# A change to a kernel

A Trainium2 kernel in Tile. Each change is traced through the code before it is run; then its result is given, and at the end why.

## The inputs

From the reference program:

~~~python
kernel_name = 'mk_adaln_attn_ffn_d2_seqx_r4_6bc801'
~~~

The reference program's inputs, by name, type and shape:

~~~text
x: float32 [2, 1024, 256]
itok_B_0_6: int32 [2]
itok_B_0_7: int32 [2]
itok_Sx32_0_1023: int32 [1024, 32]
condB_uprev: float32 [2]
itok_B_0_8: int32 [2]
mask_SxS_bk0: bool [1024, 1024]
mask_Sx32_bk1: bool [1024, 32]
L0_cond_down_w: float32 [8, 256, 128]
L0_cond_down_b: float32 [8, 128]
L0_cond_up_w: float32 [8, 128, 256]
L0_cond_up_b: float32 [8, 256]
L0_cond_ln_g: float32 [8, 256]
L0_cond_ln_b: float32 [8, 256]
L0_attn_key: float32 [4, 256, 256]
L0_attn_value: float32 [4, 256, 256]
L0_attn_time_maa_x: float32 [256]
L0_attn_time_maa_w: float32 [256]
L0_attn_time_maa_k: float32 [256]
L0_attn_time_maa_v: float32 [256]
L0_attn_time_maa_r: float32 [256]
L0_attn_time_maa_w1: float32 [256, 128]
L0_attn_time_maa_w2: float32 [4, 32, 256]
L0_attn_time_decay: float32 [256]
L0_attn_time_decay_w1: float32 [256, 64]
L0_attn_time_decay_w2: float32 [64, 256]
L0_attn_time_faaaa: float32 [4, 64]
L0_attn_W_r: float32 [256, 256]
L0_attn_W_k: float32 [256, 256]
L0_attn_W_v: float32 [256, 256]
L0_attn_W_o: float32 [256, 256]
L0_attn_ln_w: float32 [256]
L0_attn_ln_b: float32 [256]
L0_cond2_W1: float32 [256, 1024]
L0_cond2_b1: float32 [1024]
L0_cond2_W2: float32 [1024, 192]
L0_cond2_b2: float32 [192]
L0_cond2_We: float32 [8, 1024, 64]
L0_cond2_be: float32 [8, 64]
L0_ffn_Wg: float32 [256, 8]
L0_ffn_W1: float32 [8, 256, 1024]
L0_ffn_b1: float32 [8, 1024]
L0_ffn_W2: float32 [8, 1024, 256]
L0_ffn_b2: float32 [8, 256]
L1_cond_Wq: float32 [256, 256]
L1_cond_bq: float32 [256]
L1_cond_Wk: float32 [256, 256]
L1_cond_bk: float32 [256]
L1_cond_Wv: float32 [256, 256]
L1_cond_bv: float32 [256]
L1_cond_Wo: float32 [256, 256]
L1_cond_bo: float32 [256]
L1_attn_Wq: float32 [256, 16, 64]
L1_attn_Wk: float32 [256, 16, 64]
L1_attn_Wv: float32 [256, 16, 64]
L1_attn_Wo: float32 [16, 64, 256]
L1_cond2_W1: float32 [10, 256, 64]
L1_cond2_b1: float32 [10, 64]
L1_cond2_W2: float32 [10, 64, 256]
L1_cond2_b2: float32 [10, 256]
L1_cond2_gamma: float32 [10, 256]
L1_cond2_beta: float32 [10, 256]
L1_ffn_W_r: float32 [256, 256]
L1_ffn_W_k: float32 [256, 256]
L1_ffn_W_v: float32 [256, 256]
L1_ffn_mu_r: float32 [256]
L1_ffn_mu_k: float32 [256]
~~~

## The kernel

This version passes the check below. Parts that the changes do not touch are left out, as marked.

~~~python
from contextlib import ExitStack
import concourse.bass as bass
import concourse.tile as tile
from concourse import mybir
from concourse.ap import dram_disjoint_views
from concourse.masks import make_identity
from concourse._compat import with_exitstack
F32 = mybir.dt.float32
I32 = mybir.dt.int32
U8 = mybir.dt.uint8
AF = mybir.ActivationFunctionType
ALU = mybir.AluOpType
AX = mybir.AxisListType
PSUM = bass.MemoryType.PSUM
DRAM = bass.MemoryType.DRAM
P = 128
B = 2
S = 1024
T = B * S
C = 256
CK = 512
NCK = T // CK
NBLK = T // P
E = 8
CAP = 512
NSLOT = E * CAP
NEAR = 256
BIG = 1.0e30
ROW = C + 16
VEC_W = dict(
# ... lines 31 to 33 left out
VEC_AT = {}
# ... lines 35 to 38 left out
NVEC = _at
def cols(widths):
    at, out = 0, {}
    for n, w in widths:
        out[n] = (at, at + w)
        at += w
    return out, at
WA, NWA = cols([("w1", 256), ("r", 512), ("k", 512), ("v", 512), ("o", 512), ("dw1", 256), ("w2", 256), ("dw2", 256)])
W1C, NW1C = cols([("q", 512), ("k", 512), ("v", 512), ("o", 512)])
W1A, NW1A = cols([("q", 2048), ("k", 2048), ("v", 2048), ("o", 2048)])
WF, NWF = cols([("r", 512), ("k", 512), ("v", 512), ("g", 16)])
D0, ND0 = cols([("wd", 256), ("wu", 256), ("bd", 1), ("bu", 2), ("g", 2), ("b", 2)])
D2, ND2 = cols([("w1", 256), ("w2", 256), ("b1", 1), ("b2", 2), ("g", 2), ("b", 2)])
def tiles(tc, **how):
    return tc.tile_pool(reuse_waits="tile", **how)
class Ctx:
    def vec(self, name, i=0, n=1):
        a, _ = VEC_AT[name]
        return self.vecs[:, a + i : a + i + n]
def staggered(items, *steps):
    for i in range(len(items) + len(steps) - 1):
        for j, step in enumerate(steps):
            if 0 <= i - j < len(items):
                step(items[i - j])
def part(t, table, name, c=None):
    a, b = table[name]
    v = t[:, a:b]
    return v if c is None else v.rearrange("p (c n) -> p c n", c=c)
def setup(k, ctx):
    nc, tc, ins = k.nc, k.tc, k.ins
    cp = ctx.enter_context(tiles(tc, name="const", bufs=1))
    k.vecs = cp.tile([P, NVEC], F32, name="vecs")
    nc.sync.dma_start(out=k.vecs, in_=ins["vecs"])
    k.ident = cp.tile([P, P], F32, name="ident")
    make_identity(nc, k.ident)
    k.avg = cp.tile([P, P], F32, name="avg")
    nc.vector.memset(k.avg, 1.0 / C)
    k.sel64 = cp.tile([P, 2], F32, name="sel64")
# ... lines 77 to 79 left out
    k.ones = cp.tile([P, P], F32, name="ones")
    nc.vector.memset(k.ones, 1.0)
    k.eps = {}
    for n, e in (("ln", 1e-5), ("gn", 0.00064)):
        k.eps[n] = cp.tile([P, 1], F32, name=f"eps_{n}")
        nc.vector.memset(k.eps[n], e)
def load_adapter0(k, pool):
    nc, ins = k.nc, k.ins
    k.d0 = []
    for b in range(B):
        i = nc.sync.value_load(ins["ids"][0:1, b : b + 1], min_val=0, max_val=7)
        t = pool.tile([P, ND0], F32, name=f"d0_{b}")
        nc.sync.dma_start(out=t, in_=ins["d0"][bass.ds(i, 1)].rearrange("o p f -> p (o f)"))
        k.d0.append(t)
def load_attn0(k, pool, raw):
    k.wa = pool.tile([P, NWA], F32, name="wa")
    k.nc.sync.dma_start(out=k.wa, in_=k.ins["wa"])
    lvl = raw.tile([P, 6, P // 4], U8, name="lvl")
    k.nc.sync.dma_start(out=lvl, in_=k.ins["lvl"])
    k.lvl = pool.tile([P, 6, 2 * S // P, P // 4], U8, name="lvls")
    k.nc.gpsimd.tensor_copy(k.lvl, lvl.unsqueeze(2).to_broadcast([P, 6, 2 * S // P, P // 4]))
def load_cond2_0(k, pool):
    nc, ins = k.nc, k.ins
    k.c2w1 = pool.tile([P, 2, 1024], F32, name="c2w1")
    nc.sync.dma_start(out=k.c2w1, in_=ins["c2w1"])
    k.c2w2, k.c2b2 = [], []
    for b in range(B):
        i = nc.sync.value_load(ins["ids"][0:1, 2 + b : 3 + b], min_val=0, max_val=7)
        w = pool.tile([P, 8, C], F32, name=f"c2w2_{b}")
        nc.sync.dma_start(out=w[:, :, 0:192], in_=ins["c2w2"])
        nc.sync.dma_start(out=w[:, :, 192:256], in_=ins["c2we"][bass.ds(i, 1)].rearrange("o p k f -> p (o k) f"))
        v = pool.tile([P, 2], F32, name=f"c2b2_{b}")
# ... lines 112 to 116 left out
def load_late(k, pool):
    nc, ins = k.nc, k.ins
    k.wf = pool.tile([P, NWF], F32, name="wf")
    nc.sync.dma_start(out=k.wf, in_=ins["wf"])
    k.d2 = []
    for b in range(B):
        i = nc.sync.value_load(ins["ids"][0:1, 4 + b : 5 + b], min_val=0, max_val=9)
        t = pool.tile([P, ND2], F32, name=f"d2_{b}")
        nc.sync.dma_start(out=t, in_=ins["d2"][bass.ds(i, 1)].rearrange("o p f -> p (o f)"))
        k.d2.append(t)
def centre_weights(k, sp, pp, packed, table, n_wu, n_bu):
    nc = k.nc
    for t in packed:
        wu, bu = (part(t, table, n) for n in (n_wu, n_bu))
        m = sp.tile([P, 2], F32, name="cwm")
# ... lines 132 to 134 left out
        pb = pp.tile([P, CK], F32, name="nv")
# ... lines 136 to 139 left out
def inverse_root(k, sp, var, eps):
    std = sp.tile(list(var.shape), F32, name="nstd")
    k.nc.scalar.activation(std, var, AF.Sqrt, bias=k.eps[eps])
    rs = sp.tile(list(var.shape), F32, name="nrs")
    k.nc.vector.reciprocal(rs, std)
    return rs
def adapter_steps(k, sp, pp, x, ch, dst, tables, names, hid):
    nc = k.nc
    packed, table = tables
    n_wd, n_wu, n_bd, n_bu = names
    b, t0 = ch // 2, ch * CK
    ts = slice(t0, t0 + CK)
    nb = CK // P
    wd = part(packed[b], table, n_wd, 2)
    wu, bd, bu, g, bb = (part(packed[b], table, n) for n in (n_wu, n_bd, n_bu, "g", "b"))
    both = sp.tile([P, CK], F32, name="both")
    nc.gpsimd.tensor_add(both, x[:, 0, ts], x[:, 1, ts])
    pz = pp.tile([P, CK], F32, name="ad", bufs=2)
    for c in range(2):
        nc.tensor.matmul(pz, lhsT=wd[:, c, :], rhs=x[:, c, ts], start=c == 0, stop=c == 1)
    z = sp.tile([P, CK], F32, name="z")
    nc.scalar.activation(z, pz, AF.Relu, bias=bd)
    pm = pp.tile([P, CK], F32, name="ad", bufs=2)
    nc.tensor.matmul(pm, lhsT=k.avg, rhs=both, start=True, stop=True)
    y = sp.tile([P, 2, CK], F32, name="y")
    for c in range(2):
        nc.vector.tensor_sub(y[:, c, :], x[:, c, ts], pm)
    yield
    py = [pp.tile([P, CK], F32, name="ad", bufs=2) for c in range(2)]
    for c in range(2):
        hs = slice(0, hid) if hid == P else slice(c * hid, (c + 1) * hid)
        nc.tensor.matmul(py[c], lhsT=wu[hs, c * P : (c + 1) * P], rhs=z[hs], start=True, stop=True)
    for c in range(2):
        nc.vector.scalar_tensor_tensor(y[:, c, :], py[c], bu[:, c : c + 1], y[:, c, :], ALU.add, ALU.add)
    sq = sp.tile([P, 2, CK], F32, name="nsq")
    nc.scalar.activation(sq, y, AF.Square)
    both = sp.tile([P, CK], F32, name="both")
    nc.gpsimd.tensor_add(both, sq[:, 0, :], sq[:, 1, :])
    yield
    pv = pp.tile([P, nb], F32, name="nv")
    for j in range(nb):
        nc.tensor.matmul(
            pv[:, j : j + 1], lhsT=both[:, j * P : (j + 1) * P], rhs=k.avg[:, 0:1], start=True, stop=True
        )
    rs = inverse_root(k, sp, pv, "ln")
    yield
    pb = pp.tile([P, CK], F32, name="ad", bufs=2)
    for j in range(nb):
        nc.tensor.matmul(
            pb[:, j * P : (j + 1) * P], lhsT=rs[:, j : j + 1].to_broadcast([P, P]), rhs=k.ident, start=True, stop=True
        )
    for c in range(2):
        t = sp.tile([P, CK], F32, name="t")
        nc.vector.scalar_tensor_tensor(t, y[:, c, :], g[:, c : c + 1], pb, ALU.mult, ALU.mult)
        nc.scalar.activation(dst[:, c, :], t, AF.Identity, bias=bb[:, c : c + 1])
    yield
def adapted(k, sp, pp, x, it, tables, names, hid):
    q = it["q"] = sp.tile([P, 2, CK + 1], F32, name="q", bufs=2)
    if it["ch"] % 2:
        k.nc.vector.tensor_copy(q[:, :, 0:1], it["prev"]["q"][:, :, CK : CK + 1])
    else:
        k.nc.vector.memset(q[:, :, 0:1], 0.0)
    yield from adapter_steps(k, sp, pp, x, it["ch"], q[:, :, 1:], tables, names, hid)
def together(order, **steps):
    for i in order:
        if i in steps:
            next(steps[i])
def tmix_in(k, x, r, kk, w, v):
    nc, tc = k.nc, k.tc
    wa = k.wa
    w1 = part(wa, WA, "w1", 2)
    W = {n: part(wa, WA, n, 2) for n in "rkv"}
# ... lines 212 to 218 left out
    ):
        centre_weights(k, sp, ap, k.d0, D0, "wu", "bu")
        def bank(i, shape=(P, CK)):
            return pp.tile(list(shape), F32, name=f"f{i}")
        def adapt(it):
            return adapted(k, sp, ap, x, it, (k.d0, D0), ("wd", "wu", "bd", "bu"), P)
        def mix(it):
            cur = it["q"][:, :, 1:]
            xx = sp.tile([P, 2, CK], F32, name="xx", bufs=2)
            nc.vector.tensor_sub(xx, it["q"][:, :, 0:CK], cur)
            xm = sp.tile([P, 2, CK], F32, name="xm")
            for c in range(2):
                nc.vector.scalar_tensor_tensor(
                    xm[:, c, :], xx[:, c, :], k.vec("maa_x", c), cur[:, c, :], ALU.mult, ALU.add
                )
            pm = ap.tile([P, CK], F32, name="pa")
            for c in range(2):
                nc.tensor.matmul(pm, lhsT=w1[:, c, :], rhs=xm[:, c, :], start=c == 0, stop=c == 1)
            m = sp.tile([P, CK], F32, name="m")
            nc.scalar.activation(m, pm, AF.Tanh)
            mixed = it["mixed"] = {n: sp.tile([P, 2, CK], F32, name=f"x{n}", bufs=2) for n in "wkvr"}
            yield
            for c in range(2):
                pf = [bank(f) for f in range(4)]
                for f in range(4):
                    fs = slice(f * 32, f * 32 + 32)
                    nc.tensor.matmul(pf[f], lhsT=w2[fs, c * P : (c + 1) * P], rhs=m[fs, :], start=True, stop=True)
                for f, n in enumerate("wkvr"):
                    t = mixed[n][:, c, :]
                    nc.vector.scalar_tensor_tensor(t, pf[f], k.vec(f"maa_{n}", c), xx[:, c, :], ALU.add, ALU.mult)
                    nc.gpsimd.tensor_add(t, t, cur[:, c, :])
                yield
        def project(it):
# ... lines 252 to 256 left out
            dd = sp.tile([P, CK], F32, name="dd")
# ... lines 258 to 272 left out
            for c in range(2):
                e = sp.tile([P, CK], F32, name="ew", bufs=2)
# ... lines 275 to 291 left out
        def centre_values():
            wv = part(wa, WA, "v").rearrange("p (g d) -> p g d", d=64)
            mean = sp.tile([P, 8], F32, name="wvm")
            nc.vector.reduce_sum(mean, wv, axis=AX.X)
            nc.vector.tensor_scalar_mul(mean, mean, 1.0 / 64)
            nc.vector.tensor_sub(wv, wv, mean.unsqueeze(2).to_broadcast([P, 8, 64]))
        its = [dict(ch=ch) for ch in range(NCK)]
        for i in range(NCK + 2):
            steps = {}
            if i == 1:
                centre_values()
            for n, at, step in (("a", i, adapt), ("m", i - 1, mix), ("p", i - 2, project)):
                if 0 <= at < NCK:
                    its[at]["prev"] = its[at - 1]
                    steps[n] = step(its[at])
            together("apmpapmppaamppp", **steps)
def wkv(k, r, kk, w, v, y, x):
    nc, tc = k.nc, k.tc
    NC = S // P
    M = NC - 1
    H = P // 2
# ... lines 313 to 316 left out
    ):
        eye = ap.tile([P, H], F32, name="eye")
        nc.vector.tensor_add(eye, k.ident[:, 0:H], k.ident[:, H:P])
        A = [ap.tile([P, 2, 2, NC, P], F32, name=f"A{b}") for b in range(B)]
# ... lines 321 to 323 left out
        def bank(pp, shape):
            return pp.tile(shape, F32, name="sc", bufs=4)
        def diagonal(pp, b, ru):
            for c in range(2):
                ps = [bank(pp, [P, NC, H]) for par in range(2)]
                for ck in range(NC):
                    for half in range(2):
                        ts = slice(ck * P + half * H, ck * P + (half + 1) * H)
                        for par in range(2):
                            nc.tensor.matmul(
                                ps[par][halves[half], ck, :],
                                lhsT=kk[b][halves[par], c, ts],
                                rhs=ru[halves[par], c, ts],
# ... lines 337 to 339 left out
                for par in range(2):
                    nc.vector.tensor_mul(A[b][:, par, c, :, 0:H], ps[par], eye.unsqueeze(1).to_broadcast([P, NC, H]))
        def level(pp, b, l):
            h = 1 << l
            ps = [bank(pp, [P, 2, NC, H // 2]) for par in range(2)]
            for c in range(2):
                for ck in range(NC):
                    for half in range(2):
                        ts = slice(ck * P + half * H, ck * P + (half + 1) * H)
                        for par in range(2):
                            rv = r[b][halves[par], c, ts].rearrange("p (n two h) -> p n two h", two=2, h=h)
                            nc.tensor.matmul(
                                ps[par][halves[half], c, ck, :],
                                lhsT=kk[b][halves[par], c, ts],
                                rhs=rv[:, :, 1, :],
# ... lines 355 to 357 left out
            for par in range(2):
                dv = A[b][:, par, :, :, 0:H].rearrange("p c n t -> p (c n) t")
                dv = dv.rearrange("p g (n two h) -> p g n two h", two=2, h=h)[:, :, :, 1, :]
                pv = ps[par].rearrange("p c n t -> p (c n) t").rearrange("p g (n h) -> p g n h", h=h)
                if h < 16:
                    m = k.lvl[:, l].rearrange("p g (n h) -> p g n h", h=h)
# ... lines 364 to 370 left out
        def decay(sp, b, l):
            h = 1 << l
            n = 2 * S // (2 * h)
            t2 = tot[b].rearrange("p (n two) -> p n two", two=2)
            kv = kk[b].rearrange("p c (n two h) -> p (c n) two h", two=2, h=h)
            rv = r[b].rearrange("p c (n two h) -> p (c n) two h", two=2, h=h)
            nc.gpsimd.tensor_mul(kv[:, :, 0, :], kv[:, :, 0, :], t2[:, :, 1].unsqueeze(2).to_broadcast([P, n, h]))
            nc.vector.tensor_mul(rv[:, :, 1, :], rv[:, :, 1, :], t2[:, :, 0].unsqueeze(2).to_broadcast([P, n, h]))
            nt = sp.tile([P, n], F32, name=f"tot{l}", bufs=2)
            nc.vector.tensor_mul(nt, t2[:, :, 0], t2[:, :, 1])
            tot[b] = nt
        def last(pp, b):
            for c in range(2):
                ps = [bank(pp, [P, NC, H]) for par in range(2)]
                for ck in range(NC):
                    for par in range(2):
                        nc.tensor.matmul(
                            ps[par][halves[0], ck, :],
                            lhsT=kk[b][halves[par], c, ck * P : ck * P + H],
                            rhs=r[b][halves[par], c, ck * P + H : (ck + 1) * P],
# ... lines 391 to 396 left out
        def states(sp, b):
            kt = sp.tile([P, NC, C], F32, name="kt", bufs=1)
            for n in range(0, M, 2):
                e = min(n + 2, M)
                pk = qp.tile([P, 2, C], F32, name="pk")
# ... lines 402 to 407 left out
            td = sp.tile([P, 2, H, M], F32, name="td")
# ... lines 409 to 413 left out
            pd = sp.tile([P, 2, H, M], F32, name="pd", bufs=1)
            for c in range(2):
                pu = qp.tile([P, NC, H], F32, name="pu")
# ... lines 417 to 427 left out
            st = sp.tile([P, 2, H, M], F32, name="st")
# ... lines 429 to 431 left out
        def output(sp, b, st, n):
            py = [qp.tile([P, 2, 2, 2, H], F32, name=f"py{half}") for half in range(2)]
# ... lines 434 to 459 left out
            for a in range(2):
                t = sp.tile([P, 2, 2, H], F32, name="half")
                nc.scalar.copy(t, py[0][:, :, :, a])
                nc.vector.tensor_add(yv[:, :, :, a], t, py[1][:, :, :, 1 - a])
        with tiles(tc, name="wks", bufs=2) as sp, tiles(tc, name="wkp", bufs=1, space=PSUM) as pp:
            for b in range(B):
                ru = sp.tile([P, 2, S], F32, name="ru")
# ... lines 467 to 494 left out
def tmix_out(k, sp, pp, y, x, ch):
# ... lines 496 to 499 left out
    sq = sp.tile([P, 2, CK], F32, name="nsq")
    nc.scalar.activation(sq, y[:, :, ts], AF.Square)
    pv = pp.tile([P, nb * 4], F32, name="nv")
# ... lines 503 to 508 left out
    l = sp.tile([P, nb * 4, 64], F32, name="nl")
    nc.vector.tensor_copy(l, rs.unsqueeze(2).to_broadcast([P, nb * 4, 64]))
    yn = sp.tile([P, 2, CK], F32, name="yn", bufs=2)
    for c in range(2):
        pb = pp.tile([P, CK], F32, name="nb")
# ... lines 514 to 525 left out
    for c in range(2):
        po = pp.tile([P, CK], F32, name="pw", bufs=2)
# ... lines 528 to 532 left out
def cond2_0(k, x, o, choose, place):
# ... lines 534 to 538 left out
    ):
        end = len(C2CK) - 1
        for ch, (b0, nb) in enumerate(C2CK):
# ... lines 542 to 544 left out
            h = sp.tile([P, 8, CK], F32, name="h")
            for m in range(8):
                ph = pp.tile([P, CK], F32, name="ph")
# ... lines 548 to 554 left out
            for c in range(2):
                po = qp.tile([P, CK], F32, name="po")
# ... lines 557 to 569 left out
def to_tokens(k, pp, src, blk, name):
    nc = k.nc
    pt = pp.tile([P, C], F32, name=name)
    for c in range(2):
        nc.tensor.transpose(pt[:, c * P : (c + 1) * P], src[:, c, blk * P : (blk + 1) * P], k.ident)
    return pt
class Route:
    def __init__(self, k, c2, xs, rp, rt, pp, qp):
# ... lines 578 to 581 left out
        self.ct = rt.tile([P, NBLK, ROW], F32, name="ct")
        self.L = rt.tile([P, NBLK, E], F32, name="L")
        self.top = rt.tile([P, NBLK], F32, name="top")
        self.oh = [rt.tile([P, n, 2, E], F32, name=f"oh{ch}") for ch, (_, n) in enumerate(C2CK)]
        self.cum = rt.tile([P, NBLK, E], F32, name="cum")
        self.at = rt.tile([P, NBLK, 2], F32, name="at")
        self.kept = rt.tile([P, NBLK, 2], F32, name="kept")
        self.si = rt.tile([P, NBLK, 2], I32, name="si")
        self.run = rt.tile([P, 1, 2, E], F32, name="run", bufs=2)
        nc.vector.memset(self.run, 0.0)
        self.tri = tri = rt.tile([P, P], F32, name="tri")
# ... lines 593 to 596 left out
        def iota(name, shape, pattern, base, channel):
            t = rt.tile(shape, F32, name=name)
            nc.gpsimd.iota(
                t, pattern=pattern, base=base, channel_multiplier=channel, allow_small_or_imprecise_dtypes=True
            )
            return t
# ... lines 603 to 611 left out
    def choose(self, ch):
# ... lines 613 to 618 left out
        pl = self.pp.tile([P, CK // P, E], F32, name="pl")[:, 0:nb]
# ... lines 620 to 625 left out
        L = left = self.L[:, bs]
# ... lines 627 to 629 left out
        for kk in range(2):
            if kk == 0:
                mx = self.top[:, bs]
            else:
                mx = self.rt.tile([P, CK // P], F32, name="mx", bufs=2)[:, 0:nb]
            nc.vector.reduce_max(mx, left, axis=AX.X)
            cand = self.rt.tile([P, CK // P, E], F32, name="cand", bufs=2)[:, 0:nb]
            nc.vector.tensor_tensor(cand, left, mx.unsqueeze(2).to_broadcast(N3), ALU.is_equal)
            nc.vector.scalar_tensor_tensor(cand, cand, -16.0, self.ie[:, 0:nb], ALU.mult, ALU.add)
            first = self.rt.tile([P, CK // P], F32, name="first", bufs=2)[:, 0:nb]
# ... lines 640 to 642 left out
            if kk == 0:
                left = self.rt.tile([P, CK // P, E], F32, name="left", bufs=2)[:, 0:nb]
                nc.vector.scalar_tensor_tensor(left, o, -BIG, L, ALU.mult, ALU.add)
    def place(self, ch):
# ... lines 647 to 652 left out
        cum = self.pp.tile(N4, F32, name="pc")[:, 0:nb]
# ... lines 654 to 661 left out
        keep = self.rt.tile(N4, F32, name="keep", bufs=2)[:, 0:nb]
        nc.vector.scalar_tensor_tensor(keep, cum, float(CAP), oh, ALU.is_le, ALU.mult)
        slot = self.rt.tile(N4, F32, name="slots", bufs=2)[:, 0:nb]
# ... lines 665 to 667 left out
        at, kept = self.at[:, bs], self.kept[:, bs]
        nc.vector.reduce_sum(kept, keep, axis=AX.X)
        nc.vector.reduce_sum(at, slot, axis=AX.X)
        q = self.rt.tile([P, CK // P, 2], F32, name="q", bufs=2)[:, 0:nb]
# ... lines 672 to 682 left out
        run = self.rt.tile([P, 1, 2, E], F32, name="run", bufs=2)
# ... lines 684 to 686 left out
    def finish(self):
# ... lines 688 to 690 left out
        pc = self.pp.tile([P, CK // P, 2, E], F32, name="pc")
        nc.tensor.matmul(pc[:, 0, 0], lhsT=k.ones, rhs=self.run[:, 0, 0], start=True, stop=True)
        c1 = rt.tile([P, E], F32, name="c1")
        nc.vector.tensor_copy(c1, pc[:, 0, 0])
        k.more = rp.tile([P, E, CAP // P], F32, name="more")
# ... lines 696 to 701 left out
        k.cw = rp.tile([P, 2, NBLK], F32, name="cw")
        def bc(t):
            return t.unsqueeze(2).to_broadcast(N3)
        def tile3(name):
            return rt.tile(N3, F32, name=name)
        def tile2(name):
            return rt.tile([P, NBLK], F32, name=name)
# ... lines 709 to 730 left out
        for ch, (b0, nb) in enumerate(C2CK):
# ... lines 732 to 739 left out
def load_counts(k, pool):
    nc, ins = k.nc, k.ins
    k.idx = pool.tile([P, 8, 32], F32, name="idx")
    with tiles(k.tc, name="ldc", bufs=1) as lp:
        ii = lp.tile([P, 8, 32], I32, name="ii")
        nc.sync.dma_start(out=ii, in_=ins["idx"].rearrange("(q p) j -> p q j", p=P))
        mm = lp.tile([P, 8, 32], U8, name="mm")
        nc.sync.dma_start(out=mm, in_=ins["idxm"].rearrange("(q p) j -> p q j", p=P))
        mf = lp.tile([P, 8, 32], F32, name="mf")
# ... lines 749 to 752 left out
    k.lc = pool.tile([P, 8, NEAR], F32, name="lc")
    k.iok = pool.tile([P, S], F32, name="iok")
    nc.gpsimd.iota(k.iok, pattern=[[1, S]], base=0, channel_multiplier=0, allow_small_or_imprecise_dtypes=True)
def count_keys(k, sp, n, qb):
    nc = k.nc
    key = k.iok[:, 0 : n.shape[-1]]
    nc.vector.tensor_scalar(n, key, k.idx[:, qb, 0:1], None, ALU.is_equal)
    for j in range(1, 32):
        nc.vector.scalar_tensor_tensor(n, key, k.idx[:, qb, j : j + 1], n, ALU.is_equal, ALU.add)
    none = sp.tile([P, n.shape[-1]], F32, name="none")
    nc.vector.tensor_scalar(none, n, 0.0, -BIG, ALU.is_equal, ALU.mult)
    nc.vector.tensor_scalar_max(n, n, 1.0)
    nc.scalar.activation(n, n, AF.Ln)
    nc.vector.tensor_add(n, n, none)
def load_expert(k, wp, e):
    nc, ins = k.nc, k.ins
    w1 = wp.tile([P, 2, 1024], F32, name="w1")
    nc.sync.dma_start(out=w1, in_=ins["mw1"][e])
    w2 = wp.tile([P, 8, C], F32, name="w2")
    nc.sync.dma_start(out=w2, in_=ins["mw2"][e])
    return w1, w2
def moe(k, xs, ys, wp, loaded):
# ... lines 775 to 779 left out
    ):
        b2 = cp.tile([P, E * C], F32, name="b2")
        nc.sync.dma_start(out=b2, in_=ins["mb2"].to_broadcast([P, E * C]))
        rows = dram_disjoint_views(ys[:], E * 4)
        own = cp.tile([P, E, 4], F32, name="own")
# ... lines 785 to 787 left out
        for e in range(E):
            w1, w2 = loaded[e]
            xe, more = (sp.tile([P, 4, ROW], F32, name=n) for n in ("xe", "more"))
# ... lines 791 to 797 left out
            empty = sp.tile([P, 4], F32, name="empty")
            nc.vector.scalar_tensor_tensor(empty, no, 0.0, own[:, e], ALU.is_equal, ALU.mult)
            to = sp.tile([P, 4], F32, name="to")
            nc.vector.scalar_tensor_tensor(to, k.more[:, e], float(T), no, ALU.mult, ALU.add)
            row = sp.tile([P, 4], I32, name="row")
            nc.vector.scalar_tensor_tensor(row, to, -1.0, empty, ALU.add, ALU.add)
            xt = sp.tile([P, 2, CAP], F32, name="xt")
            for c in range(2):
                pt = pp.tile([P, CAP], F32, name="pt")
# ... lines 807 to 809 left out
            h = sp.tile([P, 8, CAP], F32, name="h")
            for m in range(8):
                ph = pp.tile([P, CAP], F32, name="ph")
# ... lines 813 to 817 left out
            ye = sp.tile([P, 4, C], F32, name="ye")
            for j in range(4):
                po = pp.tile([P, C], F32, name="po")
# ... lines 821 to 834 left out
def combine(k, x, ys):
    nc, tc = k.nc, k.tc
    with tiles(tc, name="mog", bufs=2) as gp, tiles(tc, name="moq", bufs=2, space=PSUM) as pp:
        for b4 in range(NCK):
            po = [pp.tile([P, CK], F32, name=f"po{c}") for c in range(2)]
            g = [gp.tile([P, 4, C], F32, name=f"g{kk}", bufs=4) for kk in range(2)]
# ... lines 841 to 843 left out
            for j in range(4):
                blk = b4 * 4 + j
                o = gp.tile([P, C], F32, name="o", bufs=4)
# ... lines 847 to 853 left out
def load_cond1(k, pool):
    nc, ins = k.nc, k.ins
    k.w1c = pool.tile([P, NW1C], F32, name="w1c")
    k.bk = pool.tile([P, 4], F32, name="bk")
# ... lines 858 to 863 left out
    u = pool.tile([P, B], F32, name="up")
    nc.sync.dma_start(out=u, in_=ins["up"].to_broadcast([P, B]))
    lam = pool.tile([P, B], F32, name="lam")
    nc.scalar.activation(lam, u, AF.Exp, scale=-5.0)
    nc.vector.tensor_scalar_mul(lam, lam, 10.0)
    k.sel = pool.tile([P, B], F32, name="sel")
    nc.vector.tensor_scalar(k.sel, lam, 1.0, None, ALU.is_ge)
    k.coef = pool.tile([P, B], F32, name="coef")
# ... lines 872 to 874 left out
    k.far = pool.tile([1, B + 1], I32, name="isfar")
def find_far(k, sp, pp):
    nc = k.nc
    far = sp.tile([P, B + 1], F32, name="far")
    nc.vector.reduce_max(far[:, 2:3], k.idx.rearrange("p q j -> p (q j)"), axis=AX.X)
    nc.vector.tensor_scalar(far[:, 2:3], far[:, 2:3], float(NEAR), None, ALU.is_ge)
    nc.vector.tensor_scalar(far[:, 0:2], k.sel, 1.0, None, ALU.is_lt)
    nc.vector.tensor_scalar_add(far[:, 0:2], far[:, 0:2], far[:, 2:3])
    nc.vector.tensor_add(far[:, 2:3], far[:, 0:1], far[:, 1:2])
    pf = pp.tile([1, B + 1], F32, name="pv")
    nc.tensor.matmul(pf, lhsT=k.ones[:, 0:1], rhs=far, start=True, stop=True)
    nc.vector.tensor_copy(k.far, pf)
def cond1_project(k, x, b, pp, qT, kT, v, keys):
# ... lines 888 to 891 left out
    for t0 in range(0, S, CK):
        for m in range(2):
            for dst, w, end in ((qT, wq, S), (kT, wk, keys)):
# ... lines 895 to 897 left out
                pq = pp.tile([P, CK], F32, name="pq")
# ... lines 899 to 915 left out
    for j in range(0, keys // P, 2):
        pv = pp.tile([P, 2, C], F32, name="pv")
# ... lines 918 to 927 left out
def cond1_divide(k, sp, bank, aU, aT, qs):
    nc = k.nc
    a = sp.tile([P, 16, 16], F32, name="a")
    def divide():
        pa = bank([P, 4, P])
        for g in range(4):
            nc.tensor.transpose(pa[:, g, :], aU[g], k.ident)
        p4 = pa.rearrange("p g (r d) -> p (g r) d", d=32)
        rd = sp.tile([P, 16], F32, name="rd")
        nc.vector.reciprocal(rd, p4[:, :, 16])
        nc.vector.tensor_mul(a, p4[:, :, 0:16], rd.unsqueeze(2).to_broadcast([P, 16, 16]))
    def back():
        pb = bank([P, 4, P])
        a2 = a.rearrange("p h d -> p (h d)")
        for c in range(2):
            nc.tensor.transpose(pb[:, c, :], a2[:, c * P : (c + 1) * P], k.ident)
        for c in range(2):
            nc.vector.tensor_scalar_add(aT[:, c, qs], pb[:, c, :], k.vec("bv", c))
    return [divide, back]
def cond1_output(k, b, o, aT, bank, halves=(0, 1)):
    nc = k.nc
    wo = part(k.w1c, W1C, "o", 2)
    def step(half, c):
        ts = slice(b * S + half * CK, b * S + (half + 1) * CK)
        ls = slice(half * CK, (half + 1) * CK)
        po = bank([P, CK])
        for i in range(2):
            nc.tensor.matmul(po, lhsT=wo[:, i, c * P : (c + 1) * P], rhs=aT[:, i, ls], start=i == 0, stop=i == 1)
        nc.scalar.activation(o[:, c, ts], po, AF.Identity, bias=k.vec("bo", c))
    return [lambda half=half, c=c: step(half, c) for half in halves for c in range(2)]
def cond1_near(k, x, o, ys):
    nc, tc = k.nc, k.tc
    nkb = NEAR // P
    with tiles(tc, name="l1r", bufs=2) as rp:
        its = []
        with tiles(tc, name="l1a", bufs=2, space=PSUM) as pp:
            combine(k, x, ys)
            find_far(k, rp, pp)
            for b in range(B):
                qT = rp.tile([P, 2, S], F32, name="qT")
                kT = rp.tile([P, 4, NEAR], F32, name="kT")
                v = rp.tile([P, nkb, 16, 32], F32, name="v")
                aT = rp.tile([P, 2, S], F32, name="aT")
# ... lines 971 to 975 left out
        ):
            def scores(it):
                b, q0, g = it["at"]
                it["ps"] = [pp.tile([P, 2, NEAR], F32, name=f"ps{i}") for i in range(4)]
# ... lines 980 to 990 left out
            def weights(it, half):
                b, q0, g = it["at"]
                for i in (2 * half, 2 * half + 1):
                    pe = sp.tile([P, 2, NEAR], F32, name="pe", bufs=10)
                    for j in range(2):
                        nm = sp.tile([P, 1], F32, name="nm", bufs=4)
# ... lines 997 to 1008 left out
            def turn(it, half):
                ptps = []
                for i in (2 * half, 2 * half + 1):
                    ptp = pp.tile([P, nkb, 2, P], F32, name="ptp", bufs=2)
                    for j in range(2):
                        for kb in range(nkb):
                            nc.tensor.transpose(ptp[:, kb, j, :], it["pe"][i][:, j, kb * P : (kb + 1) * P], k.ident)
                    ptps.append(ptp)
                for copy, ptp in zip((nc.vector.tensor_copy, nc.scalar.copy), ptps):
                    pt = sp.tile([P, nkb, 2, P], F32, name="pt", bufs=8)
                    copy(pt, ptp)
                    it.setdefault("pt", []).append(pt)
# ... lines 1021 to 1023 left out
            def bank(shape):
                spare.append(spare.pop(0))
                return pp.tile(shape, F32, name=spare[-1])
            def values(it):
# ... lines 1028 to 1031 left out
                if g == 0:
                    state["aU"] = sp.tile([P, 4, 2, P], F32, name="aU")
                aU = state["aU"]
                po = pp.tile([P, 2, P], F32, name="po")
# ... lines 1036 to 1069 left out
def cond1_any(k, x, o, b):
    tc = k.tc
    with tiles(tc, name="l1r", bufs=1) as rp:
        qT = rp.tile([P, 2, S], F32, name="qT")
        kT = rp.tile([P, 4, S], F32, name="kT")
        v = rp.tile([P, 8, 16, 32], F32, name="v")
        aT = rp.tile([P, 2, S], F32, name="aT")
# ... lines 1077 to 1084 left out
        with tiles(tc, name="l1o", bufs=4, space=PSUM) as pp:
            for step in cond1_output(k, b, o, aT, lambda shape: pp.tile(shape, F32, name="po")):
                step()
def cond1_heads(k, b, qT, kT, v, aT, sp, pp, tp):
    nc, ins = k.nc, k.ins
    state = {}
    def scores(it):
        qb, h0 = it["at"]
        if h0 == 0:
            mk8 = sp.tile([P, S], U8, name="mk8")
            nc.sync.dma_start(out=mk8, in_=ins["mask"][qb * P : (qb + 1) * P, :])
            mk = sp.tile([P, S], F32, name="mk", bufs=1)
            nc.vector.tensor_scalar_add(mk, mk8, -1.0)
            t = state["bias", qb] = sp.tile([P, S], F32, name="bias")
# ... lines 1099 to 1101 left out
        ps = [pp.tile([P, S], F32, name=f"ps{i}", bufs=1) for i in range(2)]
# ... lines 1103 to 1114 left out
        for i in range(2):
            pe = sp.tile([P, S], F32, name="pe", bufs=4)
            nm = sp.tile([P, 1], F32, name="nm")
# ... lines 1118 to 1129 left out
    def turn(it):
        it["pt"] = []
        for pe in it["pe"]:
            pt = sp.tile([P, 8, P], F32, name="pt", bufs=4)
            for half in range(2):
                ptp = pp.tile([P, 4, P], F32, name="ptp")
# ... lines 1136 to 1143 left out
    def values(it):
        qb, h0 = it["at"]
        if h0 == 0:
            state["aU"] = sp.tile([P, 4, P], F32, name="aU")
        if h0 % 4 == 0:
            state["po"] = tp.tile([P, P], F32, name="po")
# ... lines 1150 to 1162 left out
        if h0 == 14:
            bank = lambda shape: tp.tile(shape, F32, name="pa")
# ... lines 1165 to 1167 left out
def load_attn1(k, pool, names):
    for n in names:
        k.w1a[n] = pool.tile([P, 2048], F32, name=f"w1a{n}")
        k.nc.sync.dma_start(out=k.w1a[n], in_=part(k.ins["w1a"], W1A, n))
def attn1(k, ci, x):
    nc, tc = k.nc, k.tc
    wk, wv = (k.w1a[n].rearrange("p (c n) -> p c n", c=2) for n in "kv")
    NB = S // P
    G = S // 16
    with tiles(tc, name="a1r", bufs=1) as rp, tiles(tc, name="a1s", bufs=2) as sp:
        tri = rp.tile([P, 2, P], F32, name="tri")
        nc.gpsimd.memset(tri, 1.0)
        wbs = rp.tile([P, 4, G + 2 * P + G], F32, name="wbs")
# ... lines 1181 to 1202 left out
        near = rp.tile([P, 2, P], U8, name="near")
        for i, t in enumerate((wbs[:, 3, left], wbs[:, 0, right])):
            nc.vector.tensor_scalar(near[:, i], t, 0.0, None, ALU.is_ge)
        for b in range(B):
            kT = rp.tile([P, 8, S], F32, name="kT")
            v = rp.tile([P, NB, 1024], F32, name="v")
            g = rp.tile([P, 2, 2, G], F32, name="g")
            sk = rp.tile([P, 8, G], F32, name="sk")
            sv = rp.tile([P, 8, 2, 64], F32, name="sv")
# ... lines 1212 to 1217 left out
            with tiles(tc, name="a1a", bufs=3, space=PSUM) as pp:
                for m in range(8):
                    ms = slice(m * P, (m + 1) * P)
                    for half in range(2):
                        ts = slice(b * S + half * CK, b * S + (half + 1) * CK)
                        ls = slice(half * CK, (half + 1) * CK)
                        pq = pp.tile([P, CK], F32, name="pq")
                        for c in range(2):
                            nc.tensor.matmul(pq, lhsT=wk[:, c, ms], rhs=ci[:, c, ts], start=c == 0, stop=c == 1)
                        nc.scalar.copy(kT[:, m, ls], pq)
                    pg = pp.tile([P, G], F32, name="pg", bufs=2)
                    for c in range(2):
                        nc.tensor.matmul(pg, lhsT=wk[:, c, ms], rhs=g[:, c, 0, :], start=c == 0, stop=c == 1)
                    nc.vector.tensor_copy(sk[:, m, :], pg)
                for half in range(2):
                    hs = slice(half * CK, (half + 1) * CK)
                    for j in range(NB):
                        pv = pp.tile([P, CK], F32, name="pv")
# ... lines 1236 to 1240 left out
                        if j % 2:
                            nc.scalar.copy(v[:, j, hs], pv)
                        else:
                            nc.vector.tensor_copy(v[:, j, hs], pv)
                    pv = pp.tile([P, CK], F32, name="pv")
# ... lines 1246 to 1258 left out
            ):
                attn1_heads(k, b, x, ci, kT, v, sk, sv, (wbs, near, tri), rp, sp, pp, yp)
def attn1_heads(k, b, x, ci, kT, v, sk, sv, masks, rp, sp, pp, yp):
    nc = k.nc
# ... lines 1263 to 1265 left out
    NB = S // P
    G = S // 16
    rows = {}
    W = 2 * P + G
    def inner(n):
        return 0 < n < NB - 1
    def queries(n):
        qT = rp.tile([P, 8, 2 * P], F32, name="qT", bufs=2)
        for m in range(0, 8, 4):
            pq = pp.tile([P, 4, 2 * P], F32, name="ps")
# ... lines 1276 to 1286 left out
    def scores(it):
# ... lines 1288 to 1290 left out
        if m == 4 and n % 2 == 1 and n + 1 < NB:
            queries(n + 1)
        k0 = max(0, n - 1) * P
        nk = 3 * P if inner(n) else 2 * P
        hps = [slice(64 * i, 64 * i + 64) for i in range(2)]
        keys = (slice(3 * P - nk, 3 * P), slice(G, G + nk))
        sums = (slice(3 * P, 3 * P + G), slice(0, G))
        used = (slice(P, P + W), slice(0, W))
        it["pe"] = []
        for pair in range(2):
            ps = pp.tile([P, 2, CK], F32, name="ps")
            pe = sp.tile([P, 2, W], F32, name="pe", bufs=4)
            den = sp.tile([P, 2], F32, name="den", bufs=4)
            nm = sp.tile([P, 2], F32, name="nm", bufs=4)
            qs = [rows["qT", n // 2][hp, m + pair, (n % 2) * P : (n % 2 + 1) * P] for hp in hps]
            for i, hp in enumerate(hps):
                nc.tensor.matmul(
                    ps[:, i, keys[i]], lhsT=qs[i], rhs=kT[hp, m + pair, k0 : k0 + nk], start=True, stop=True
                )
            for i, hp in enumerate(hps):
                nc.tensor.matmul(ps[:, i, sums[i]], lhsT=qs[i], rhs=sk[hp, m + pair, :], start=True, stop=True)
            if inner(n):
                nc.vector.copy_predicated(ps[:, 0, 2 * P : 3 * P], near[:, 0], ps[:, 0, 0:P])
                nc.vector.copy_predicated(ps[:, 1, G : G + P], near[:, 1], ps[:, 1, G + 2 * P : G + 3 * P])
            for i in range(2):
                nc.vector.tensor_tensor_reduce(
                    out=pe[:, i],
                    in0=ps[:, i, used[i]],
                    in1=wbs[:, 0 if n == 0 else 3 if n == NB - 1 else 1 + i, (1 - i) * G : (1 - i) * G + W],
                    scale=-1.0,
                    scalar=0.0,
# ... lines 1322 to 1328 left out
            extra = sp.tile([P, 2], F32, name="extra", bufs=3)
            nc.scalar.activation(extra, nm, AF.Exp)
            rd = sp.tile([P, 2], F32, name="rd", bufs=3)
# ... lines 1332 to 1336 left out
    def turn(it):
        n, m = it["at"]
        pt = [yp.tile([P, 4, P], F32, name=f"pt{j}") for j in range(2)]
        pts = yp.tile([P, 2, P], F32, name="pts")
        for pair in range(2):
            pe = it["pe"][pair].rearrange("p i w -> p (i w)")
            for i in range(2):
                for j in range(2):
                    at = i * 3 * P + j * P
                    nc.tensor.transpose(pt[1 - j if i and inner(n) else j][:, 2 * pair + i, :], pe[:, at : at + P], k.ident)
            nc.tensor.transpose(pts[:, pair, :], pe[:, 2 * P : 3 * P], k.ident)
        ptt = it["pt"] = sp.tile([P, 3, 4, P], F32, name="ptt")
        its = it["pts"] = sp.tile([P, 2, P], F32, name="ptts")
        nc.scalar.copy(ptt[:, 0], pt[0])
        if inner(n):
            for i in range(2):
                nc.vector.tensor_mul(ptt[:, 1 + i], pt[1], tri[:, i : i + 1, :].to_broadcast([P, 4, P]))
        else:
            nc.vector.tensor_copy(ptt[:, 1], pt[1])
        nc.scalar.copy(its, pts)
    def values(it):
        n, m = it["at"]
        k0 = max(0, n - 1)
        if inner(n):
            blocks = [(0, v[:, n]), (1, v[:, n - 1]), (2, v[:, n + 1])]
        else:
            blocks = [(0, v[:, k0]), (1, v[:, k0 + 1])]
        blocks.append((3, sv.rearrange("p m i d -> p (m i d)")))
        if m % 4 == 0:
            rows["py"] = yp.tile([P, 4, P], F32, name="py")
        py = rows["py"]
        for pair in range(2):
            for j, keys in blocks:
                for i in range(2):
                    hs = slice((2 * (m + pair) + i) * 64, (2 * (m + pair) + i) * 64 + 64)
                    nc.tensor.matmul(
                        py[64 * i : 64 * i + 64, (m + pair) % 4, :],
                        lhsT=keys[:, hs],
                        rhs=it["pts"][:, pair, :] if j == 3 else it["pt"][:, j, 2 * pair + i, :],
                        start=j == 0,
                        stop=j == 3,
                    )
        m += 1
        if m % 4 == 3:
            if n % 2 == 0 and m == 3:
                rows["yT"] = rp.tile([P, 8, 2 * P], F32, name="yT")
# ... lines 1383 to 1386 left out
    def output(n):
        yT = rows["yT"]
        ts = slice(b * S + (n - 1) * P, b * S + (n + 1) * P)
        po = pp.tile([P, 2, CK], F32, name="ps")
        for c in range(2):
            for m in range(8):
                nc.tensor.matmul(
                    po[:, c, 0 : 2 * P], lhsT=wo[:, m, c * P : (c + 1) * P], rhs=yT[:, m, :], start=m == 0, stop=m == 7
                )
        nc.vector.tensor_add(x[:, :, ts], x[:, :, ts], po[:, :, 0 : 2 * P])
    items = [dict(at=(n, m)) for n in range(NB) for m in range(0, 8, 2)]
    for i, it in enumerate(items):
        it["no"] = i
    staggered(items, scores, turn, values)
def ffn1(k, x, out):
# ... lines 1402 to 1407 left out
    ):
        centre_weights(k, sp, ap, k.d2, D2, "w2", "b2")
        def adapt(it):
            return adapted(k, sp, ap, x, it, (k.d2, D2), ("w1", "w2", "b1", "b2"), 64)
        def ffn(it):
            ch = it["ch"]
            cur, prev = it["q"][:, :, 1:], it["q"][:, :, 0:CK]
            df = sp.tile([P, 2, CK], F32, name="df")
            nc.vector.tensor_sub(df, cur, prev)
            mix = {n: sp.tile([P, 2, CK], F32, name=f"x{n}") for n in "rk"}
            def mixed(n):
                for c in range(2):
                    nc.vector.scalar_tensor_tensor(
                        mix[n][:, c, :], df[:, c, :], k.vec(f"mu{n}", c), prev[:, c, :], ALU.mult, ALU.add
                    )
            def tokens(l, w, j0):
                t = pp.tile([P, 2, C], F32, name="f")
                for j in range(2):
                    js = slice((j0 + j) * P, (j0 + j + 1) * P)
                    for i in range(2):
                        nc.tensor.matmul(t[:, j, :], lhsT=l[:, i, js], rhs=w[:, i, :], start=i == 0, stop=i == 1)
                return t
            mixed("k")
            ka = sp.tile([P, 2, CK], F32, name="ka")
            for c in range(2):
                pk = pp.tile([P, CK], F32, name="f")
                for i in range(2):
                    nc.tensor.matmul(
                        pk, lhsT=wk[:, i, c * P : (c + 1) * P], rhs=mix["k"][:, i, :], start=i == 0, stop=i == 1
                    )
                nc.scalar.activation(ka[:, c, :], pk, AF.Relu)
            nc.gpsimd.tensor_mul(ka, ka, ka)
            yield
            mixed("r")
            o = sp.tile([P, 4, C], F32, name="o")
            for j in range(0, 4, 2):
                nc.scalar.activation(o[:, j : j + 2, :], tokens(mix["r"], wr, j), AF.Sigmoid)
                yield
            for j in range(0, 4, 2):
                px = pp.tile([P, 2, C], F32, name="f")
                for jj in range(2):
                    t0 = (ch * 4 + j + jj) * P
                    for c in range(2):
                        nc.tensor.transpose(px[:, jj, c * P : (c + 1) * P], x[:, c, t0 : t0 + P], k.ident)
                yield
                oj = o[:, j : j + 2, :]
                nc.vector.tensor_mul(oj, oj, tokens(ka, wv, j))
                nc.vector.tensor_add(oj, oj, px)
                t0 = (ch * 4 + j) * P
                nc.sync.dma_start(out=out[t0 : t0 + 2 * P, :].rearrange("(j p) f -> p j f", p=P), in_=oj)
                yield
        its = [dict(ch=ch) for ch in range(NCK)]
        for i in range(NCK + 1):
            steps = {}
            for n, at, step in (("a", i, adapt), ("f", i - 1, ffn)):
                if 0 <= at < NCK:
                    its[at]["prev"] = its[at - 1]
                    steps[n] = step(its[at])
            together("afaffaffaff", **steps)
@with_exitstack
def program(ctx: ExitStack, tc: tile.TileContext, ins, out):
# ... lines 1469 to 1471 left out
    dp = ctx.enter_context(tc.tile_pool(name="dram", bufs=1, space=DRAM))
    xs = dp.tile([2 * NSLOT + 2 * T, ROW], F32, name="xs")
    ys = dp.tile([3 * T + NSLOT, C], F32, name="ys")
    xp = ctx.enter_context(tiles(tc, name="xres", bufs=1))
    x = xp.tile([P, 2, T], F32, name="x")
    xv = ins["xT"].rearrange("(c p) t -> p c t", p=P)
    setup(k, ctx)
    for ch in range(NCK):
        ts = slice(ch * CK, (ch + 1) * CK)
        nc.scalar.dma_start(out=x[:, :, ts], in_=xv[:, :, ts])
    lp = ctx.enter_context(tiles(tc, name="late", bufs=1))
    with tiles(tc, name="w0", bufs=1) as wp:
        load_adapter0(k, wp)
        with tiles(tc, name="rkwv", bufs=1) as ap:
            r, kk, w = ([ap.tile([P, 2, S], F32, name=f"{n}{b}") for b in range(B)] for n in "rkw")
            v = ap.tile([P, NBLK, C], F32, name="v")
            with tiles(tc, name="zero", bufs=1) as zp:
                load_attn0(k, wp, zp)
                load_late(k, lp)
                z = zp.tile([P, ROW], F32, name="z")
# ... lines 1492 to 1500 left out
            with tiles(tc, name="y0", bufs=1) as yp:
                y = yp.tile([P, 2, T], F32, name="y")
                wkv(k, r, kk, w, v, y, x)
    k.w1a = {}
    with tiles(tc, name="c", bufs=1) as cp, tiles(tc, name="w3k", bufs=1, side="right") as kp:
        c2 = cp.tile([P, 2, T], F32, name="c2")
# ... lines 1507 to 1538 left out
    def pm(w):
        c = w.shape[0] // P
        return w.reshape(c, P, -1).transpose(1, 0, 2).reshape(P, -1)
    def pv(v):
        return v.reshape(-1, P).T
    def twice(w, axis):
        return np.concatenate([w, w], axis)
    def quads(w):
        w = w.reshape(2, 4, 2, 16, *w.shape[1:])
        return w.swapaxes(1, 2).reshape(256, *w.shape[4:])
# ... lines 1549 to 1584 left out
    def pack(parts, table):
        return np.concatenate([parts[n] for n in table], -1)
# ... lines 1587 to 1607 left out
def kernel(**inputs):
# ... lines 1609 to 1612 left out
    ins = {
        n[3:]: nc.dram_tensor(n, v.shape, mybir.dt.from_np(v.dtype), kind="ExternalInput").ap()
        for n, v in arrays.items()
    }
    out = nc.dram_tensor("out_x", (T, C), F32, kind="ExternalOutput").ap()
# ... lines 1618 to 1622 left out
~~~

## The check

Each version is built for the chip and then run in the instruction-level simulator with its race detector on. The run must end, and the outputs must be finite and agree with the reference within bounds. A version can fail by a data race, a semaphore race, a deadlock, NaN or inf, wrong values, a read of memory that it has not written, or a refusal by the build. The simulator fills memory that was never written with NaN and refuses most reads of bytes that still belong to an earlier tile. Tile gives a tile its slot at its first write; tiles of one tag take their slots in the order in which the code first writes them, while other ready work may be reordered; a deadlock over slots is found when the kernel is built.

## Change 1, to the kernel above

~~~diff
--- before.py
+++ after.py
@@ -1303,10 +1303,23 @@
             den = sp.tile([P, 2], F32, name="den", bufs=4)
             nm = sp.tile([P, 2], F32, name="nm", bufs=4)
             qs = [rows["qT", n // 2][hp, m + pair, (n % 2) * P : (n % 2 + 1) * P] for hp in hps]
-            for i, hp in enumerate(hps):
-                nc.tensor.matmul(
-                    ps[:, i, keys[i]], lhsT=qs[i], rhs=kT[hp, m + pair, k0 : k0 + nk], start=True, stop=True
-                )
+            if inner(n):
+                for half in range(2):
+                    rows_ = slice(64 * half, 64 * half + 64)
+                    for i, hp in enumerate(hps):
+                        at = keys[i].start + 64 * half
+                        nc.tensor.matmul(
+                            ps[rows_, i, at : at + nk - 64],
+                            lhsT=qs[i][:, rows_],
+                            rhs=kT[hp, m + pair, k0 + 64 * half : k0 + nk - 64 + 64 * half],
+                            start=True,
+                            stop=True,
+                        )
+            else:
+                for i, hp in enumerate(hps):
+                    nc.tensor.matmul(
+                        ps[:, i, keys[i]], lhsT=qs[i], rhs=kT[hp, m + pair, k0 : k0 + nk], start=True, stop=True
+                    )
             for i, hp in enumerate(hps):
                 nc.tensor.matmul(ps[:, i, sums[i]], lhsT=qs[i], rhs=sk[hp, m + pair, :], start=True, stop=True)
             if inner(n):
~~~

### Trace

1. The diff has one hunk, in `scores` of `attn1_heads`. For `inner(n)` it replaces one matmul per head (128 query rows by `nk` keys) with two per head, each 64 query rows by `nk - 64` keys. It touches the PSUM tile `ps` (tag "ps", `[P, 2, CK]`), and the operands `qs[i]` and `kT[hp, m + pair, ...]`. The `else` branch keeps the old matmul. No pool, tag, shape or semaphore is altered, and the readers of `ps` are unchanged.

2. Constants. `P = 128`, `S = 1024`, `NB = 8`, `G = 64`, `W = 320`. `inner(n)` holds for n = 1..6, where `nk = 384`. Then `keys = ((0,384), (64,448))`, `sums = ((384,448), (0,64))`, `used = ((128,448), (0,320))`. One `ps[:, i]` is 512 fp32, which is 2 KiB, so head 0 lies in one bank and head 1 in the next.

3. Operand shapes and legality. `qs[i]` is 64 partitions by 128 columns, so `qs[i][:, rows_]` is 64 by 64. The output `ps[rows_, i, at : at + 320]` has 64 partitions starting at 0 or 64 and 320 columns. The moving slice has 320 columns: half 0 takes `kT[k0 : k0+320]`, half 1 takes `kT[k0+64 : k0+384]`. For n = 6, `k0 = 640`, and the last column is 1023, inside S. Output start partitions 0 and 64 are column-tile positions the Trainium skill's TensorE page allows, and the widest write ends at 448 of 512. Shapes agree, and each write stays in one bank.

4. Can the new matmuls collide in a bank? Head 0 uses row tile 0 and bank 0 of the tile, head 1 uses row tile 64 and bank 1. The two halves of one head are two column tiles of one row tile, in the same bank but in disjoint quadrants. The PSUM page of the Trainium skill forbids only different row tiles in one bank at once and lets column tiles share one. The sums matmul for head i uses the same `hp`, hence the same row tile. That suspicion closes.

5. Do the `start=True` flags destroy anything? `first_mm` clears bits over the bank in the quadrants written, not data. Each matmul is its own complete group with `stop=True`, and nothing accumulates, so the clearing has no effect on values.

6. What is written, n = 1, m = 0, pair 0 (the first inner trip), head 0. Half 0: rows 0..63, columns 0..319. Half 1: `at = 0 + 64`, rows 64..127, columns 64..383. Sums: all rows, columns 384..447. Not written: rows 0..63 columns 320..383, and rows 64..127 columns 0..63. Head 1: half 0 writes rows 0..63 columns 64..383, half 1 rows 64..127 columns 128..447, sums columns 0..63. Not written: rows 0..63 columns 384..447, and rows 64..127 columns 64..127.

7. Who reads those holes? The next instruction for an inner block is `nc.vector.copy_predicated(ps[:, 0, 2 * P : 3 * P], near[:, 0], ps[:, 0, 0:P])`. Its source operand is all 128 rows of columns 0..127. Rows 64..127 columns 0..63 are in that operand, and step 6 shows no write to them in this tile. The second, `copy_predicated(ps[:, 1, G : G + P], near[:, 1], ps[:, 1, G + 2 * P : G + 3 * P])`, has source columns 320..447. Rows 0..63 columns 384..447 lie in it and are equally unwritten.

8. Could the predicate make it harmless in value? The layout puts block n-1 in source columns j and block n+1 in destination columns j. If the band takes key j of the left block for j > q and of the right block for j < q, the holes are never selected: at rows q ≥ 64, j < 64 the predicate is false, and at rows q < 64, j ≥ 64 it is true, so the destination hole is filled from a written source. The lines building `wbs` are left out, so this band cannot be proved from what is printed, though the split by 64 fits it. Under that band the selected values would be right. The instruction still names the whole source as an operand, and the unselected bytes are part of the read.

9. What do those bytes hold? The "ps" slot has been used before by `queries`, by score tiles of n = 0, and by other pools over the same banks. The n = 0 score tiles write head 0 columns 128..447 only; `queries` declares `[P, 4, 2 * P]` over both banks. Whichever came last, the bytes in the hole were not written under the new tile: they belong to an earlier tile or were never written. The simulator refuses most reads of bytes still belonging to an earlier tile, and unwritten memory is NaN. Does any printed line write rows 64..127, columns 0..63 between allocation and the copy? Only the two matmul loops and the sums matmul precede it, and none does.

10. Middle and last trips. n = 3 and n = 6 have the same `keys`, so the holes recur in every inner tile. The `else` trips n = 0 and n = 7 write head 0 columns 128..383 and 384..447, exactly `used[0]`, and head 1 columns 64..319 with 0..63, exactly `used[1]`; neither executes the predicated copies. Those trips are clean.

11. The later reader, `tensor_tensor_reduce` with `in0=ps[:, i, used[i]]`, covers head 0 columns 128..447. Rows 0..63 columns 320..383 there have been written only through the predicated copy. With the band of step 8 every such element is selected, so this read adds nothing provided a predicated write counts. For head 1, rows 64..127 columns 64..127 follow the same pattern. The first fault stays the source read of step 7.

12. Ordering: all matmuls and copies share tile `ps`, and Tile orders same-bank access between TensorE and VectorE, so no race is added. No new allocation occurs, so slot order is unchanged and no deadlock is added.

13. Weighing. Operands are legal, banks are safe, and the final scores look right if the mask is the expected band. What remains is certain on every schedule: the first inner block's `copy_predicated` takes a source holding a 64 by 64 corner that this tile never wrote. Whether the simulator checks masked-off source elements is the only room for a pass; as the operand is read whole, the forecast is a refused read of unwritten or stale PSUM, at n = 1, m = 0, head 0.

Verdict before the run: it reads memory that it has not written, or goes out of bounds (chance of passing: 13 in 100).

### Result

The version read memory that it had not written, or went out of bounds.

~~~text
RuntimeError: Attempt to read data for psum tensor ps_16534 (id: 1685) accessed memory that's potentially conflicting with
  - ps_16281 (line 1275, id: 1665)
~~~

## Trying a fix

Steps 6, 7 and 9 found it. `ps_16534` is the score tile; `ps_16281` (line 1275) is the `pq` of `queries`, whose bytes remain in the corner. The repair must name only written source corners, and fill the unwritten destination corners; head 1 has the same slip.

~~~diff
--- before.py
+++ after.py
@@ -1324,6 +1324,15 @@
                 nc.tensor.matmul(ps[:, i, sums[i]], lhsT=qs[i], rhs=sk[hp, m + pair, :], start=True, stop=True)
             if inner(n):
-                nc.vector.copy_predicated(ps[:, 0, 2 * P : 3 * P], near[:, 0], ps[:, 0, 0:P])
-                nc.vector.copy_predicated(ps[:, 1, G : G + P], near[:, 1], ps[:, 1, G + 2 * P : G + 3 * P])
+                for i, d0, s0 in ((0, 2 * P, 0), (1, G, G + 2 * P)):
+                    for j in range(2):
+                        band = slice(64 * j, 64 * j + 64)
+                        nc.vector.copy_predicated(
+                            ps[band, i, d0 + 64 * j : d0 + 64 * j + 64],
+                            near[band, i, band],
+                            ps[band, i, s0 + 64 * j : s0 + 64 * j + 64],
+                        )
+                    full = slice(64 * i, 64 * i + 64)
+                    off = 64 * (1 - i)
+                    nc.vector.tensor_copy(ps[full, i, d0 + off : d0 + off + 64], ps[full, i, s0 + off : s0 + off + 64])
             for i in range(2):
                 nc.vector.tensor_tensor_reduce(
~~~

Every predicated source and destination is now a written 64 by 64 corner. The plain copies fill head 0 rows 0..63 columns 320..383 and head 1 rows 64..127 columns 64..127 from written scores, so both `used` ranges are complete. The remaining risk is the left-out mask: the corners left out must be all false and those copied plainly all true, which the triangular `tri` and the change itself suggest. No tile or slot is added, so a pass is likely. Chance of passing: 87 in 100.

The patched version passed the check.

The run bears out that every byte read is now written, and its outputs, within the bounds, support the guess at the left-out mask lines without proving it for each corner; the patched version was not run on a chip. The patch cures the fault and keeps the narrowed matmuls. It gives up two whole-block copies for four predicated and two plain ones per pair. The same hole in head 1 is mended too, but no run tested that part alone.

## Why change 1 failed

The rule that decides the case is in the check's text and in the message: a read of PSUM bytes that still belong to an earlier tile is refused. The message names neither the reading instruction nor the corner, so the first `copy_predicated` as the reader, with its source counted whole, is likely, not shown. Its destination also holds an unwritten corner, and the patch mends both.

Before the change the matmul over all rows and `keys[i]` protected these lines: it wrote head 0 columns 0..383 and head 1 columns 64..447 on all rows.

On a chip the stale corner would matter only if `near` selected it. The band in `wbs` is left out, so harm is not settled; chip behaviour is not run.

The trace in hindsight. Steps 6 and 7 decided it: the holes recount correctly, and the source of the first `copy_predicated` contains one. Step 8 is false for head 1: "The layout puts block n-1 in source columns j" holds for head 0 only, since head 1's source, columns 320..447, is block n+1 and its destination, 64..191, is block n-1. That changes nothing in the finding. Steps 8 and 11 rest on the left-out `wbs` lines; the pass of the patched version, which relies on the same band, supports them. In step 9, "other pools over the same banks" is a guess. The result settles that step's open owner: a tile allocated in `queries`. It does not settle the doubt of step 13: a refused read would show that masked-off source elements are checked only if the refused bytes were those of the source, and the message does not say which operand was refused.

To carry over. When a matmul is narrowed to the part of a PSUM tile whose values survive a later mask, compare the written rows and columns with everything that later instructions read from it: the whole source of the predicated copy, elements the mask would drop included, and the destination elements that the copy leaves as they were and a later instruction reads.
